# Two-layer graph attention network with normalised inputs and masked softmax

A Trainium2 kernel in raw Bass, and a series of changes to it. Each change is traced through the code, then its result is given.

The kernel runs two graph-attention layers over `B` batches, in phases `A`, `AB` and `B`, so that layer 0 of one batch can share a phase with layer 1 of the batch before it. SP loads `x_in` and the weights, stores results and issues the DMA transposes; GpSimd issues the adjacency loads and computes the normalisation factors; ScalarE, TensorE and VectorE do the activations, the products in PSUM, and the statistics and reductions. Adjacency chunk `q` goes in `CH` pieces `r`: `load_adj` fills `adj_rows[:, r, :]`, and `turn_mask` transposes that into slot `q % MSLOTS` of `mask`, which VectorE waits for at each chunk. All order between engines comes from explicit semaphores: `adj_loaded[r]` tells SP that a piece has landed, and `mask_in[r]` tells GpSimd and VectorE that it has been transposed.

## The inputs

The reference program's inputs, by name, type and shape:

~~~text
x: float32 [8, 2048, 256]
adj: int32 [8, 2048, 2048]
L0_gnn_W: float32 [256, 256]
L0_gnn_a_src: float32 [256]
L0_gnn_a_dst: float32 [256]
L1_gnn_W: float32 [256, 256]
L1_gnn_b: float32 [256]
L1_gnn_a: float32 [4, 128]
~~~

## The kernel

This version passes the check below. Parts that the changes do not touch are left out, as marked.

~~~python
import concourse.bass as bass
from concourse import mybir
from contextlib import ExitStack
def gat_two_layers(nc: bass.Bass, x_in: bass.AP, adj: bass.AP, W0: bass.AP, a0_src: bass.AP, a0_dst: bass.AP,
                   W1: bass.AP, b1: bass.AP, a1: bass.AP, out: bass.AP):
    fp32, bf16, fp16 = mybir.dt.float32, mybir.dt.bfloat16, mybir.dt.float16
    u8, i8, u32, fp8 = mybir.dt.uint8, mybir.dt.int8, mybir.dt.uint32, mybir.dt.float8e4
    ALU, ACT, AX = mybir.AluOpType, mybir.ActivationFunctionType, mybir.AxisListType
    B, N, F = x_in.shape
    P = 128
    KC = F // P
    NJ = N // P
    CH = 4
    NC = NJ // CH
    CI = CH * P
    H = a1.shape[0]
    C = F // H
    E0 = F + 2
    EH = C + 2
    E1 = H * EH
    HEADS = (1, H)
    COLS = (E0, E1)
    RING = 4
    JG = 4
    G = NJ // JG
    HG = H * G
    BRING = 4
    CRING = 2
    AB_GROUPS = [0, 1]
    B_GROUPS = [0, 1, 4, 7, 10, 13]
    LEAD = 4
    CF = C + 1
    NS, NN = 3 * CF, 2 * CF
    ROWS = CH
    LOW = 2.0 ** 11
    LEAKY = 0.2
    EPS = 1e-5
    TINY = 1.2e-38
    CHUNKS = B * NC
    UNITS = P // NJ
    XSLOTS = 2 * NC
    MSLOTS = NC + 2
# ... lines 43 to 51 left out
            eb = [("EB", h)] if do_b else []
            if not last:
                events += [a[0], a[1], g[0], g[1], a[2]] + load + [g[2], a[3], g[3]] + eb
            else:
                events += [a[0], a[1], a[2], a[3]] + ea + [g[0], g[1]] + load
                events += [g[2], g[3]] + x1 + eb
        return [e for e in events if e]
    def compared(kind):
        vec = {"A": [], "AB": AB_GROUPS, "B": B_GROUPS}[kind]
        return vec, [i for i in range(HG) if i not in vec]
    def vector_order(kind, events):
        work = [e for e in events if e[0] in ("A", "G", "X1")]
        own = compared(kind)[0]
        out_order = []
        for i, e in enumerate(work):
            nxt = work[i + 1] if i + 1 < len(work) else None
            if e[0] == "A":
                if nxt and nxt[0] == "G" and G * nxt[1] + nxt[2] not in own:
                    out_order += [("N", nxt[1], nxt[2]), e, ("S", nxt[1], nxt[2])]
                else:
                    out_order += [e]
            elif e[0] == "X1":
                out_order += [e]
            elif ("N", e[1], e[2]) not in out_order:
                out_order += [("C0", e[1], e[2])] if G * e[1] + e[2] in own else []
                out_order += [("N", e[1], e[2]), ("S", e[1], e[2])]
            if e[0] == "G" and e[1:] == (1, 0):
                out_order += [("MEAN",)]
        return out_order
    step_a = order(1, 0, 1)
    STEP_A_FIRST, STEP_A, STEP_A_END = step_a, step_a[:4] + [("X1", 1)] + step_a[4:], [("X1", 0)]
    STEP_AB, STEP_AB_NO_LOAD, STEP_B = order(1, 1, 1), order(1, 1, 0), order(0, 1, 0)
    NR = CRING
    ctx = ExitStack()
    with ctx:
        def sb(name, shape, dt=fp32):
            return ctx.enter_context(nc.sbuf_tensor(name, shape, dt))
        def pb(name, shape, dt=fp32):
            return ctx.enter_context(nc.psum_tensor(name, shape, dt))
        def sem(name):
            return ctx.enter_context(nc.semaphore(name))
        AT_TILES = max(BRING * 2 * JG * CI, NJ * E1 * 4)
        AT_C = AT_TILES + RING * CI * 4
        AT_NUMA = AT_C + CRING * JG * CI
        AT_NUMS = AT_NUMA + CH * (F + 1) * 4
        AT_NUMN = AT_NUMS + CH * NS * 4
        shared = sb("shared", [P, AT_NUMN + CH * NN * 4], u8)
        def part(at, size, dt):
            return shared[:, at:at + size].bitcast(dt)
        bits = part(0, BRING * 2 * JG * CI, fp8).rearrange("p (r t j i) -> p r t j i", r=BRING, t=2, j=JG // 2)
        tiles = part(AT_TILES, RING * CI * 4, fp32).rearrange("p (r i) -> p r i", r=RING)
        cmp = part(AT_C, CRING * JG * CI, i8).rearrange("p (r j i) -> p r j i", r=CRING, j=JG // 2)
        numA = part(AT_NUMA, CH * (F + 1) * 4, fp32).rearrange("p (k e) -> p k e", k=CH)
        numS = part(AT_NUMS, CH * NS * 4, fp32).rearrange("p (k e) -> p k e", k=CH)
        numN = part(AT_NUMN, CH * NN * 4, fp32).rearrange("p (k e) -> p k e", k=CH)
        S1 = part(0, NJ * E1 * 4, fp32).rearrange("p (j e) -> p j e", j=NJ)
        yT = part(AT_TILES, 2 * KC * CI * 4, fp32).rearrange("p (s k i) -> p s k i", s=2, k=KC)
        y = part(AT_C, 2 * CH * F * 4, fp32).rearrange("p (s k f) -> p s k f", s=2, k=CH)
        Wn = part(AT_TILES, 2 * KC * F * 4, fp32).rearrange("p (l k f) -> p l k f", l=2, k=KC)
        split = part(AT_NUMS, CH * H * CF * 4, fp32).rearrange("p (j e) -> p j e", e=CF)
        squares = part(AT_NUMS, KC * F * 4, fp32).rearrange("p (k f) -> p k f", k=KC)
        assert AT_C + 2 * CH * F * 4 <= AT_NUMS
        assert 2 * CI <= E1 * 4
        c0 = sb("c0", [P, JG // 2, 2 * CI], u8)
        mask = sb("mask", [P, MSLOTS, NJ // 2, 2 * CI], u8)
        xb = sb("xb", [P, XSLOTS, CH, F])
        S0 = sb("S0", [P, NJ, E0])
        Sw = sb("Sw", [P, NJ, H, 3, CF], bf16)
        Sv = sb("Sv", [P, NJ, H, 2, CF], fp16)
        Rb = sb("Rb", [P, H + 1, CI])
        adj_rows = sb("adj_rows", [P, ROWS, N], fp8)
        WT = [sb("WT0", [P, KC, E0]), sb("WT1", [P, KC, E1])]
        a_cols = sb("a_cols", [P, KC, 2 + 2 * H])
        b_col = sb("b_col", [P, KC])
        bias = sb("bias", [P, E1])
        ident = sb("ident", [P, P])
        mean_h = [sb("mean_h0", [P, E0]), sb("mean_h1", [P, E1])]
        ysum = sb("ysum", [P, 2, KC, NC])
        ysums = sb("ysums", [P, KC])
        stats = sb("stats", [P, 3, CH, 6])
        mv = sb("mv", [P, 3, CH, 2])
        var_eps = sb("var_eps", [P, 3, CH])
        neg_mean = sb("neg_mean", [P, 3, CH])
        half = sb("half", [P, CH])
        minus_half = sb("minus_half", [P, CH])
        minus_one = sb("minus_one", [P, CH])
        alone_now = sb("alone_now", [P, CH])
        rstd = sb("rstd", [P, 2, NC, CH])
        shift = sb("shift", [P, 2, NC, CH])
        w_norm = sb("w_norm", [P, KC])
        b_abs = sb("b_abs", [P, KC])
        f_bound = sb("f_bound", [P, KC])
        scale = sb("scale", [P, H])
        scale_inv = sb("scale_inv", [P, H])
        d_part = [sb("d_part0", [P, 1]), sb("d_part1", [P, H])]
        d_max = [sb("d_max0", [P, 1]), sb("d_max1", [P, H])]
        dd = [sb("dd0", [P, NJ, 1]), sb("dd1", [P, NJ, H])]
        ss = [sb("ss0", [P, NJ, 1]), sb("ss1", [P, NJ, H])]
        w = [sb("w0", [P, NJ, 1]), sb("w1", [P, NJ, H])]
        v = [sb("v0", [P, NJ, 1]), sb("v1", [P, NJ, H])]
        wv = sb("wv", [P, NJ, H])
        R = sb("R", [P, UNITS, NJ])
        R_rows = sb("R_rows", [UNITS * NJ, P])
        Rs = sb("Rs", [P, NJ, H])
        alone = sb("alone", [P, NC, CH])
        denA = sb("denA", [P, CH])
        denB = sb("denB", [P, CH])
        R_dram = nc.dram_tensor("R_dram", [B, UNITS, N], fp32, kind="Internal").ap()
        accA = pb("accA", [P, CH, 512])
        accB = pb("accB", [P, 3, 512])
        misc_ps = pb("misc_ps", [P, 512])
        S_AT = ((0, 0), (0, NS), (1, 0), (2, 0))
        N_AT = ((1, NS), (1, NS + NN), (2, NS), (2, NS + NN))
        def sums(kind, h):
            return accA if kind == "B" and h % 2 == 0 else accB
        names = """w_loaded consts prep_t prep_e bound setup x_loaded0 x_loaded1 x_loaded2 x_loaded3 adj0 adj1 adj2 adj3
            mask_in0 mask_in1 mask_in2 mask_in3
            stats_done0 stats_done1 mv_ready0 mv_ready1 ve_ready0 ve_ready1 rstd_ready0 rstd_ready1
            norm_ready0 norm_ready1 y_ready yt_turned yt_ready feat_done feat_moved0 feat_moved1
            chain exp_ready scaled hv_ready ones_ready s_made s_chain n_made n_high n_rest sw_ready sv_ready
            misc_done misc_used tile_ready tile_free c_ready c0_ready n_ready bits_ready bits_free
            a_moved a_den a_rec a_sum x1_ready mean_added b_moved b_sum b_den x2_ready
            out_done rows_out rb_in0 rb_in1 rb_in2 rb_in3 rb_in4 passed""".split()
        S = {n: sem(n) for n in names}
        x_loaded = [S[f"x_loaded{t}"] for t in range(NC)]
        adj_loaded = [S[f"adj{r}"] for r in range(ROWS)]
        mask_in = [S[f"mask_in{r}"] for r in range(ROWS)]
        rb_in = [S[f"rb_in{u}"] for u in range(H + 1)]
        def of_pair(w, first, count):
            return slice(2 * first + w, 2 * (first + count), 2)
        def heads_view(L, col):
            if L == 0:
                return S0[:, :, F + col:F + col + 1]
            return S1.rearrange("p j (h e) -> p j h e", h=H)[:, :, :, C + col]
        def layer_index(ph, L):
            return 2 * ph if L == 0 else 2 * ph - 1
        def compares_before(kind, n):
            if kind == "B":
                first = NC * (B - 1)
                return [len(ab) * first + len(b) * (n - (NC + first))
                        for ab, b in zip(compared("AB"), compared("B"))]
            return [len(ab) * (n - NC) for ab in compared("AB")]
        def misc_before_layer(kind, ph, L):
            if kind == "A":
                return 0
            return 6 * ph - 3 + (3 if L == 0 else 0)
        def compared_before(kind, n, h):
            own, theirs = [sum(i < G * h + G for i in part_) for part_ in compared(kind)[::-1]]
            before = compares_before(kind, n)
            return before[1] + own, before[0] + theirs
        def wait(eng, s, value):
            if not isinstance(value, int) or value > 0:
                eng.wait_ge(s, value)
        def wait_alone(eng, s, value):
            wait(eng, s, value)
            eng.sem_inc(S["passed"], 1)
        def phases_written_out(eng, features, steps, first_chunk):
            features("A", 0)
            first_chunk()
            steps("A", STEP_A_FIRST, 0, 0)
            for c in range(1, NC):
                steps("A", STEP_A, 0, c)
            steps("A", STEP_A_END, 0, NC - 1)
            for ph in range(1, B):
                features("AB", ph)
                for c in range(NC):
                    steps("AB", STEP_AB if ph < B - 1 or c < NC - 2 else STEP_AB_NO_LOAD, ph, c)
            features("B", B)
            for c in range(NC):
                steps("B", STEP_B, B, c)
        def phases(eng, features, steps, first_chunk=lambda: None):
            features("A", 0)
            first_chunk()
            steps("A", STEP_A_FIRST, 0, 0)
            with eng.Fori(1, NC) as c:
                steps("A", STEP_A, 0, c)
            steps("A", STEP_A_END, 0, NC - 1)
            with eng.Fori(1, B - 1) as ph:
                features("AB", ph)
                with eng.Fori(0, NC - 1) as c:
                    steps("AB", STEP_AB, ph, c)
                steps("AB", STEP_AB, ph, NC - 1)
            features("AB", B - 1)
            with eng.Fori(0, NC - 2) as c:
                steps("AB", STEP_AB, B - 1, c)
            steps("AB", STEP_AB_NO_LOAD, B - 1, NC - 2)
            steps("AB", STEP_AB_NO_LOAD, B - 1, NC - 1)
            features("B", B)
            with eng.Fori(0, NC) as c:
                steps("B", STEP_B, B, c)
        block = ctx.enter_context(nc.Block())
        @block.sync
        def _(sp):
            def load_x(m, t):
                return sp.dma_start(xb[:, m % XSLOTS, :, :].rearrange("p (t w) f -> p t (w f)", w=2),
                                    x_rows[m, :, :, :]).then_inc(x_loaded[t], 16)
            def turn_mask(q):
                for r in range(CH):
                    sp.wait_ge(adj_loaded[r], 16 * q + 16)
                    sp.dma_start_transpose(mask[:, q % MSLOTS, :, :].bitcast(bf16)[:, :, r * P:(r + 1) * P],
                                           adj_rows[:, r, :].bitcast(bf16)).then_inc(mask_in[r], 16)
            x_rows = x_in.rearrange("b (c t p w) f -> (b c) p t (w f)", t=CH // 2, p=P, w=2)
            out_rows = out.rearrange("b (c t p w) f -> (b c) p t (w f)", t=CH // 2, p=P, w=2)
            for L, Wd in enumerate((W0, W1)):
                sp.dma_start(Wn[:, L, :, :], Wd.rearrange("(k p) f -> p k f", p=P)).then_inc(S["w_loaded"], 16)
            sp.wait_ge(S["consts"], 1)
            with nc.allow_non_contiguous_dma("small vectors, once"):
                for col, a in enumerate((a0_dst, a0_src)):
                    sp.dma_start(a_cols[:, :, col], a.rearrange("(k p) -> p k", p=P)).then_inc(S["w_loaded"], 16)
                sp.dma_start(b_col[:, :], b1.rearrange("(k p) -> p k", p=P)).then_inc(S["w_loaded"], 16)
                for h in range(H):
                    p0, k = h * C % P, h * C // P
                    for which in range(2):
                        sp.dma_start(a_cols[p0:p0 + C, k, 2 + 2 * h + which],
                                     a1[h, (1 - which) * C:(2 - which) * C]).then_inc(S["w_loaded"], 16)
            sp.dma_start(bias[:, :].rearrange("p (h e) -> p h e", h=H)[:, :, 0:C],
                         b1.rearrange("(h c) -> h c", h=H).partition_broadcast(P)).then_inc(S["w_loaded"], 16)
            for m in range(XSLOTS):
                if m >= NC:
                    sp.wait_ge(x_loaded[m - NC], 16)
                load_x(m, m % NC)
            def store(m):
                sp.wait_ge(S["x2_ready"], H * m + (H + 1))
                sp.dma_start(out_rows[m, :, :, :],
                             xb[:, m % XSLOTS, :, :].rearrange("p (t w) f -> p t (w f)", w=2)).then_inc(S["out_done"], 16)
                sp.wait_ge(S["out_done"], 16 * m + 16)
            def store_rows(kind, ph, L):
                i, units = layer_index(ph, L), slice(H, H + 1) if L == 0 else slice(0, H)
                sp.wait_ge(S["misc_used"], misc_before_layer(kind, ph, L) + 3)
                sp.dma_start(R_dram[ph - L, units, :].rearrange("u (j p) -> (u j) p", p=P),
                             R_rows[units.start * NJ:units.stop * NJ, :]).then_inc(S["rows_out"], 16)
                sp.wait_ge(S["rows_out"], 16 * i + 16)
            def load_rb(b, c, u):
                sp.dma_start(Rb[:, u, :], R_dram[b, u, c * CI:(c + 1) * CI].partition_broadcast(P)).then_inc(rb_in[u], 16)
            def step(kind, ph, c):
                n = NC * ph + c
                if kind != "A" and c + 1 < NC:
                    for h in range(H):
                        on_act, on_dve = compared_before(kind, n, h)
                        sp.wait_ge(S["c_ready"], on_act)
                        sp.wait_ge(S["c0_ready"], on_dve)
                        load_rb(ph - 1, c + 1, h)
                        if h == H - 2 and kind != "B":
                            sp.wait_ge(S["tile_ready"], NJ * n + NJ)
                            load_rb(ph, c + 1, H)
                elif c + 1 < NC:
                    sp.wait_ge(S["tile_ready"], NJ * n + NJ)
                    load_rb(ph, c + 1, H)
                m = n - NC
                if kind != "A":
                    store(m)
                    if m + XSLOTS < CHUNKS:
                        load_x(m + XSLOTS, c)
                if m + MSLOTS < CHUNKS:
                    turn_mask(m + MSLOTS)
            turn_mask(0)
            for ph in range(B + 1):
                kind = "A" if ph == 0 else "AB" if ph < B else "B"
                if kind != "A":
                    store_rows(kind, ph, 1)
                    for h in range(H):
                        load_rb(ph - 1, 0, h)
                if kind != "B":
                    store_rows(kind, ph, 0)
                    load_rb(ph, 0, H)
                if kind == "A":
                    turn_mask(1)
                for c in range(NC):
                    step(kind, ph, c)
        @block.gpsimd
        def _(pool):
            adj_view = adj.rearrange("b (q t p w) n -> (b q) t w p n", t=CH // 2, p=P, w=2)
            def load_adj(q, r):
                wait(pool, mask_in[r], 16 * q)
                pool.dma_start(adj_rows[:, r, :], adj_view[q, r // 2, r % 2, :, :]).then_inc(adj_loaded[r], 16)
            pool.sem_inc(S["x1_ready"], 1)
            pool.sem_inc(S["norm_ready1"], 1)
            pool.sem_inc(S["x2_ready"], 1)
            pool.memset(a_cols[:, :, :], 0.0).then_inc(S["consts"], 1)
            for r in range(ROWS):
                load_adj(0, r)
            pool.memset(half[:, :], 0.5)
            pool.memset(minus_half[:, :], -0.5)
            pool.memset(minus_one[:, :], -1.0)
            pool.memset(R[:, :, :], 0.0)
            pool.memset(ident[:, :], 0.0).then_inc(S["consts"], 1)
            pool.wait_ge(S["consts"], 2)
            pool.affine_select(out=ident[:, :], in_=ident[:, :], compare_op=ALU.not_equal, fill=1.0, base=0,
                               pattern=[[-1, P]], channel_multiplier=1).then_inc(S["consts"], 1)
            pool.wait_ge(S["bound"], 1)
            pool.tensor_tensor(w_norm[:, :], w_norm[:, :], half[:, 0:KC], ALU.pow).then_inc(S["bound"], 1)
            pool.wait_ge(S["bound"], 4)
            pool.tensor_tensor(scale[:, :], scale_inv[:, :], minus_one[:, 0:H], ALU.pow).then_inc(S["bound"], 1)
            def norm(L, n, slot, place):
                mv_ready, ve_ready = S[f"mv_ready{L}"], S[f"ve_ready{L}"]
                rstd_ready, norm_ready = S[f"rstd_ready{L}"], S[f"norm_ready{L}"]
                if L == 0:
                    wait_alone(pool, norm_ready, n - 1)
                wait_alone(pool, mv_ready, n + 1)
                pool.tensor_scalar(var_eps[:, slot, :], mv[:, slot, :, 1], EPS, None, ALU.add)
                pool.tensor_scalar(neg_mean[:, slot, :], mv[:, slot, :, 0], -1.0, None, ALU.mult)\
                    .then_inc(ve_ready, 1)
                pool.wait_ge(ve_ready, n + 1)
                pool.tensor_tensor(rstd[:, L, place, :], var_eps[:, slot, :], minus_half[:, :], ALU.pow)\
                    .then_inc(rstd_ready, 1)
                pool.wait_ge(rstd_ready, n + 1)
                pool.tensor_tensor(shift[:, L, place, :], rstd[:, L, place, :], neg_mean[:, slot, :], ALU.mult)\
                    .then_inc(norm_ready, 1)
            def features(kind, ph):
                if kind == "A":
                    for t in range(NC):
                        norm(0, t, t % 2, t)
                    return
                if kind == "AB":
                    for t in range(NC):
                        norm(0, NC * ph + t, t % 2, t)
                wait_alone(pool, S["exp_ready"], 4 * ph)
                pool.tensor_tensor(v[1][:, :, :], v[1][:, :, :],
                                   scale[:, :].unsqueeze(1).to_broadcast([P, NJ, H]), ALU.mult)
                pool.tensor_tensor(Rs[:, :, :], R[:, 0:H, :].rearrange("p u j -> p j u"),
                                   scale_inv[:, :].unsqueeze(1).to_broadcast([P, NJ, H]), ALU.mult)\
                    .then_inc(S["scaled"], 1)
                wait_alone(pool, S["scaled"], ph)
                def raw_of(t):
                    return S1[:, CH * t:CH * t + CH, :].rearrange("p j (h e) -> p (j h) e", h=H)[:, :, 0:CF]
                def rest(t):
                    high = Sv[:, CH * t:CH * t + CH, :, 0, :].rearrange("p j h e -> p (j h) e")
                    wait_alone(pool, S["n_high"], NC * (ph - 1) + (t + 1))
                    pool.tensor_tensor(raw_of(t), raw_of(t), high, ALU.subtract).then_inc(S["n_rest"], 1)
                for t in range(NC):
                    wait_alone(pool, S["s_made"], NC * (ph - 1) + (t + 1))
                    vs = v[1][:, CH * t:CH * t + CH, :].rearrange("p j h -> p (j h)").unsqueeze(2)
                    pool.tensor_tensor(raw_of(t), raw_of(t), vs.to_broadcast([P, CH * H, CF]), ALU.mult)\
                        .then_inc(S["n_made"], 1)
                    if t:
                        rest(t - 1)
                rest(NC - 1)
            def steps(kind, events, ph, c):
                n = ph * NC + c
                for e in events:
                    if e[0] == "X1":
                        norm(1, n - e[1], 2, c - e[1])
                    elif e[0] == "EB":
                        h = e[1]
                        g = H * (n - NC) + h
                        xs = xb[:, (n + NC) % XSLOTS, :, h * C:(h + 1) * C]
                        ns, nn = numS[:, :, 0:CF], numN[:, :, 0:CF]
                        def done(i):
                            wait_alone(pool, S["b_sum"], 6 * g + (i + 1))
# ... lines 401 to 428 left out
            def first_chunk():
                for r in range(ROWS):
                    load_adj(1, r)
            phases_written_out(pool, features, steps, first_chunk)
        @block.scalar
        def _(act):
            act.sem_inc(S["a_moved"], 1)
            act.sem_inc(S["b_moved"], 1)
            for L in range(2):
                for k in range(KC):
                    i = 2 * (KC * L + k)
                    act.wait_ge(S["prep_t"], i + 1)
                    src = accA[:, 0, 0:F]
                    if L == 0:
                        nc.scalar.activation(WT[0][:, k, 0:F], src, ACT.Copy).then_inc(S["prep_e"], 1)
                    else:
                        nc.scalar.activation(WT[1][:, k, :].rearrange("p (h e) -> p h e", h=H)[:, :, 0:C],
                                             src.rearrange("p (h c) -> p h c", h=H), ACT.Copy)\
                            .then_inc(S["prep_e"], 1)
                    act.wait_ge(S["prep_t"], i + 2)
                    if L == 0:
                        nc.scalar.activation(WT[0][:, k, F:F + 2], accA[:, 1, 0:2], ACT.Copy)\
                            .then_inc(S["prep_e"], 1)
                    else:
                        nc.scalar.activation(WT[1][:, k, :].rearrange("p (h e) -> p h e", h=H)[:, :, C:C + 2],
                                             accA[:, 1, 0:2 * H].rearrange("p (h e) -> p h e", h=H), ACT.Copy)\
                            .then_inc(S["prep_e"], 1)
            act.wait_ge(S["prep_t"], 4 * KC + 1)
            nc.scalar.activation(bias[:, :].rearrange("p (h e) -> p h e", h=H)[:, :, C:C + 2],
                                 accA[:, 2, 0:2 * H].rearrange("p (h e) -> p h e", h=H), ACT.Copy)\
                .then_inc(S["prep_e"], 1)
            def move_rows(kind, ph, L):
                i = layer_index(ph, L)
                act.wait_ge(S["misc_done"], misc_before_layer(kind, ph, L) + 3)
                wait(act, S["rows_out"], 16 * i)
                nc.scalar.activation(R_rows[:, :], misc_ps[:, 0:P], ACT.Copy).then_inc(S["misc_used"], 1)
            def norm(ph, L, t, ks=range(CH)):
                f, s = NC * layer_index(ph, L) + t, t % 2
                wait(act, S["yt_turned"], f - 1)
                wait_alone(act, S[f"norm_ready{L}"], NC * (ph - L) + (t + 1 + L))
                for k in ks:
                    nc.scalar.activation(y[:, s, k, :], xb[:, (NC * (ph - L) + t) % XSLOTS, k, :], ACT.Relu,
                                         bias=shift[:, L, t, k:k + 1], scale=rstd[:, L, t, k:k + 1])\
                        .then_inc(S["y_ready"], 1)
            def features(kind, ph):
                def move_yt(L, t):
                    f, s = NC * layer_index(ph, L) + t, t % 2
                    act.wait_ge(S["yt_turned"], f + 1)
                    wait(act, S["feat_done"], CH * (f - 1))
                    for k in range(KC):
                        nc.scalar.activation(yT[:, s, k, :], accA[:, k, :], ACT.Copy,
                                             accum_out=ysum[:, L, k, t:t + 1]).then_inc(S["yt_ready"], 1)
                def move_features(t, ks):
                    for k in ks:
                        act.wait_ge(S["feat_done"], CH * (NC * layer_index(ph, 0) + t) + (k + 1))
                        nc.scalar.activation(S0[:, CH * t + k, :], accA[:, 2 + k % 2, 0:E0], ACT.Copy)\
                            .then_inc(S["feat_moved0"], 1)
                def exps(L):
                    i = layer_index(ph, L)
                    act.wait_ge(S["chain"], 4 * i + 4)
                    nc.scalar.activation(v[L][:, :, :], dd[L][:, :, :], ACT.Exp, scale=LEAKY)\
                        .then_inc(S["exp_ready"], 1)
                    if L == 1:
                        nc.scalar.activation(wv[:, :, :], dd[1][:, :, :], ACT.Exp)
                    nc.scalar.activation(w[L][:, :, :], dd[L][:, :, :], ACT.Exp, scale=1 - LEAKY)
                    units = slice(H, H + 1) if L == 0 else slice(0, H)
                    nc.scalar.activation(R[:, units, :].rearrange("p u j -> p j u"), ss[L][:, :, :], ACT.Exp,
                                         scale=-(1 - LEAKY)).then_inc(S["exp_ready"], 1)
                    act.wait_ge(S["exp_ready"], 2 * i + 2)
                def scale_features(t):
                    for j in range(CH * t, CH * t + CH):
                        nc.scalar.activation(S0[:, j, 0:F], S0[:, j, 0:F], ACT.Copy, scale=v[0][:, j, :])
                    js = slice(CH * t, CH * t + CH)
                    nc.scalar.activation(S0[:, js, F:F + 1], v[0][:, js, :], ACT.Copy).then_inc(S["hv_ready"], 1)
                def low(t):
                    act.wait_ge(S["n_rest"], NC * (ph - 1) + (t + 1))
                    nc.scalar.activation(Sv[:, CH * t:CH * t + CH, :, 1, :].rearrange("p j h e -> p (j h) e"),
                                         S1[:, CH * t:CH * t + CH, :]
                                         .rearrange("p j (h e) -> p (j h) e", h=H)[:, :, 0:CF],
                                         ACT.Copy, scale=LOW).then_inc(S["sv_ready"], 1)
                if kind != "A":
                    move_yt(1, 0)
                    wait(act, S["x1_ready"], NC * ph + 1)
                    norm(ph, 1, 1)
                    for t in range(1, NC):
# ... lines 514 to 555 left out
                def compare(i):
                    h, g, place = i // G, i % G, mine.index(i)
                    slot = place % CRING
                    if first_of[h] == i:
                        act.wait_ge(rb_in[h], 16 * (n - NC) + 16)
                    used = mine[place - CRING] if place >= CRING else mine[place - CRING] - HG
                    act.wait_ge(S["n_ready"], HG * (n - NC) + (NR + used + 1))
                    for jj in range(JG):
                        last = nc.scalar.activation(cmp[:, slot, jj // 2, of_pair(jj % 2, 0, CI)], Rb[:, h, :], ACT.Sign,
                                                    bias=w[1][:, JG * g + jj, h:h + 1], scale=-1.0)
                    last.then_inc(S["c_ready"], 1)
# ... lines 567 to 603 left out
        def _(pe):
            pe.wait_ge(S["consts"], 3)
            pe.wait_ge(S["w_loaded"], 16 * (6 + 2 * H))
            for L in range(2):
                acols = a_cols[:, :, 0:2] if L == 0 else a_cols[:, :, 2:2 + 2 * H]
                na = 2 * HEADS[L]
                for k in range(KC):
                    i = 2 * (KC * L + k)
                    wait(pe, S["prep_e"], i)
                    for o in range(KC):
                        last = nc.tensor.transpose(accA[:, 0, o * P:(o + 1) * P],
                                                   Wn[:, L, o, k * P:(k + 1) * P], ident[:, :])
                    last.then_inc(S["prep_t"], 1)
                    for o in range(KC):
                        last = nc.tensor.matmul(accA[:, 1, 0:na], Wn[:, L, o, k * P:(k + 1) * P],
                                                acols[:, o, :], start=o == 0, stop=o == KC - 1)
                    last.then_inc(S["prep_t"], 1)
            for o in range(KC):
                last = nc.tensor.matmul(accA[:, 2, 0:2 * H], b_col[:, o:o + 1].to_broadcast([P, P]),
                                        a_cols[:, o, 2:2 + 2 * H], start=o == 0, stop=o == KC - 1)
            last.then_inc(S["prep_t"], 1)
            pe.wait_ge(S["bound"], 3)
            for o in range(KC):
                last = nc.tensor.transpose(accA[:, 3, o * P:(o + 1) * P],
                                           f_bound[:, o:o + 1].to_broadcast([P, P]), ident[:, :])
            last.then_inc(S["prep_t"], 1)
            pe.wait_ge(S["prep_e"], 4 * KC + 1)
            def features(kind, ph):
                def turn_y(L, t):
                    f, s = NC * layer_index(ph, L) + t, t % 2
                    wait(pe, S["yt_ready"], 2 * f)
                    for k in range(CH):
                        pe.wait_ge(S["y_ready"], CH * f + (k + 1))
                        for kc in range(KC):
                            last = nc.tensor.transpose(accA[:, kc, k * P:(k + 1) * P],
                                                       y[:, s, k, kc * P:(kc + 1) * P], ident[:, :])
                    last.then_inc(S["yt_turned"], 1)
                def feats(L, t):
                    f, s = NC * layer_index(ph, L) + t, t % 2
                    pe.wait_ge(S["yt_ready"], 2 * f + 2)
                    for k in range(CH):
                        if L == 0 and kind == "AB" and CH * t + k < 2:
                            pe.wait_ge(S["feat_moved1"], CH * NC * ph + (k - 1))
                        elif CH * t + k >= 2:
                            pe.wait_ge(S[f"feat_moved{L}"], CH * NC * (ph - L) + (CH * t + k - 1))
                        for kc in range(KC):
                            last = nc.tensor.matmul(accA[:, 2 + k % 2, 0:COLS[L]], yT[:, s, kc, k * P:(k + 1) * P],
                                                    WT[L][:, kc, :], start=kc == 0, stop=kc == KC - 1)
                        last.then_inc(S["feat_done"], 1)
                def turn_max(L):
                    i, m = layer_index(ph, L), misc_before_layer(kind, ph, L)
                    pe.wait_ge(S["chain"], 4 * i + 1)
                    wait(pe, S["misc_used"], m)
                    for h in range(HEADS[L]):
                        last = nc.tensor.transpose(misc_ps[:, h * P:(h + 1) * P],
                                                   d_part[L][:, h:h + 1].to_broadcast([P, P]), ident[:, :])
                    last.then_inc(S["misc_done"], 1)
                def mean(L):
                    i, m = layer_index(ph, L), misc_before_layer(kind, ph, L)
                    pe.wait_ge(S["chain"], 4 * i + 2)
                    pe.wait_ge(S["misc_used"], m + 1)
                    for kc in range(KC):
                        last = nc.tensor.matmul(misc_ps[:, 0:COLS[L]], ysums[:, kc:kc + 1].to_broadcast([P, P]),
                                                WT[L][:, kc, :], start=kc == 0, stop=kc == KC - 1)
                    last.then_inc(S["misc_done"], 1)
                def turn_rows(L):
                    pe.wait_ge(S["exp_ready"], 2 * layer_index(ph, L) + 2)
                    pe.wait_ge(S["misc_used"], misc_before_layer(kind, ph, L) + 2)
                    nc.tensor.transpose(misc_ps[:, 0:P], R[:, :, :].rearrange("p u j -> p (u j)"), ident[:, :])\
                        .then_inc(S["misc_done"], 1)
# ... lines 674 to 743 left out
        def _(dve):
            dve.sem_inc(S["tile_free"], RING)
            dve.sem_inc(S["bits_free"], BRING)
            dve.sem_inc(S["n_ready"], NR)
            dve.wait_ge(S["w_loaded"], 16 * (6 + 2 * H))
            nc.vector.tensor_tensor(squares, Wn[:, 1, :, :], Wn[:, 1, :, :], ALU.mult).then_inc(S["setup"], 1)
            nc.vector.scalar_tensor_tensor(out=b_abs[:, :], in0=b_col[:, :], scalar=-1.0, in1=b_col[:, :],
                                           op0=ALU.mult, op1=ALU.max).then_inc(S["setup"], 1)
            dve.wait_ge(S["setup"], 2)
            nc.vector.tensor_reduce(w_norm[:, :], squares, AX.X, ALU.add).then_inc(S["bound"], 1)
            dve.wait_ge(S["bound"], 2)
            nc.vector.scalar_tensor_tensor(out=f_bound[:, :], in0=w_norm[:, :], scalar=float(F) ** 0.5,
                                           in1=b_abs[:, :], op0=ALU.mult, op1=ALU.add).then_inc(S["bound"], 1)
            dve.wait_ge(S["prep_t"], 4 * KC + 2)
            nc.vector.tensor_reduce(scale_inv[:, :], accA[:, 3, 0:F].rearrange("p (h c) -> p h c", h=H),
                                    AX.X, ALU.max).then_inc(S["setup"], 1)
            dve.wait_ge(S["setup"], 3)
            nc.vector.tensor_scalar(scale_inv[:, :], scale_inv[:, :], 1.0, 2.0 ** -14, ALU.max, ALU.mult)\
                .then_inc(S["bound"], 1)
            def mean_variance(L, n, slot, used):
                wait_alone(dve, S[f"norm_ready{L}"], used)
                for k in range(CH):
                    last = nc.vector.bn_stats(stats[:, slot, k, :], xb[:, n % XSLOTS, k, :])
                last.then_inc(S[f"stats_done{L}"], 1)
                wait_alone(dve, S[f"stats_done{L}"], n + 1)
                for k in range(CH):
                    last = nc.vector.bn_aggr(mv[:, slot, k, :], stats[:, slot, k, :])
                last.then_inc(S[f"mv_ready{L}"], 1)
            def features(kind, ph):
                def statistics0(t):
                    dve.wait_ge(x_loaded[t], 16 * ph + 16)
                    mean_variance(0, NC * ph + t, t % 2, NC * ph + t - 1)
                def move_features(t):
                    for k in range(CH):
                        g = CH * (NC * layer_index(ph, 1) + t) + k
                        dve.wait_ge(S["feat_done"], g + 1)
                        nc.vector.tensor_tensor(S1[:, CH * t + k, :], accA[:, 2 + k % 2, 0:E1], bias[:, :], ALU.add)\
                            .then_inc(S["feat_moved1"], 1)
                def maxima(L):
                    first = NC * layer_index(ph, L)
                    dve.wait_ge(S[f"feat_moved{L}"], CH * NC * (ph - L + 1))
                    nc.vector.tensor_reduce(d_part[L][:, :], heads_view(L, 0).rearrange("p j h -> p h j"),
                                            AX.X, ALU.max).then_inc(S["chain"], 1)
                    dve.wait_ge(S["yt_ready"], 2 * (first + NC))
                    if L == 0 and kind == "AB":
                        dve.wait_ge(S["misc_done"], misc_before_layer(kind, ph, 1) + 2)
                    nc.vector.tensor_reduce(ysums[:, :], ysum[:, L, :, :], AX.X, ALU.add).then_inc(S["chain"], 1)
# ... lines 791 to 804 left out
                def mean(L):
                    m = misc_before_layer(kind, ph, L)
                    dve.wait_ge(S["misc_done"], m + 2)
                    if L == 0:
                        nc.vector.tensor_scalar(mean_h[0][:, :], misc_ps[:, 0:E0], 1.0 / N, None, ALU.mult)\
                            .then_inc(S["misc_used"], 1)
                    else:
                        nc.vector.scalar_tensor_tensor(out=mean_h[1][:, :], in0=misc_ps[:, 0:E1], scalar=1.0 / N,
                                                       in1=bias[:, :], op0=ALU.mult, op1=ALU.add)\
                            .then_inc(S["misc_used"], 1)
# ... lines 815 to 840 left out
                def high(t):
                    dve.wait_ge(S["n_made"], NC * (ph - 1) + (t + 1))
                    nc.vector.tensor_copy(Sv[:, CH * t:CH * t + CH, :, 0, :].rearrange("p j h e -> p (j h) e"),
                                          S1[:, CH * t:CH * t + CH, :]
                                          .rearrange("p j (h e) -> p (j h) e", h=H)[:, :, 0:CF])\
                        .then_inc(S["n_high"], 1)
# ... lines 847 to 882 left out
            def steps(kind, events, ph, c):
# ... lines 884 to 886 left out
                for e in vector_order(kind, events):
                    if e[0] == "A":
                        j = e[1]
                        if j == 0:
                            dve.wait_ge(rb_in[H], 16 * n + 16)
                            for r in range(ROWS):
                                dve.wait_ge(mask_in[r], 16 * n + 16)
                        if j % 2 == 0:
                            dve.wait_ge(S["tile_free"], NJ * n + (j + 2))
# ... lines 896 to 964 left out
def kernel(x, adj, L0_gnn_W, L0_gnn_a_src, L0_gnn_a_dst, L1_gnn_W, L1_gnn_b, L1_gnn_a):
# ... lines 966 to 968 left out
    nc = bacc.Bacc("TRN2", target_bir_lowering=False, num_devices=1)
    given = dict(x=x, adj=adj, W0=L0_gnn_W, a0_src=L0_gnn_a_src, a0_dst=L0_gnn_a_dst,
                 W1=L1_gnn_W, b1=L1_gnn_b, a1=L1_gnn_a)
    arrays = {f"in_{name}": np.ascontiguousarray(a) for name, a in given.items()}
    args = [nc.dram_tensor(name, a.shape, mybir.dt.from_np(a.dtype), kind="ExternalInput").ap()
            for name, a in arrays.items()]
    out = nc.dram_tensor("out", arrays["in_x"].shape, mybir.dt.float32, kind="ExternalOutput").ap()
# ... lines 976 to 978 left out
~~~

## The check

Each version is built for the chip and then run in the instruction-level simulator with its race detector on. The run must end, and the outputs must be finite and agree with the reference within bounds. A version can fail by a data race (a PSUM bank conflict among them), a semaphore race, a deadlock, NaN or inf, wrong values, a read of memory that it has not written, or a refusal by the build. The simulator fills memory that was never written with NaN and refuses most reads of bytes that still belong to an earlier tile.

## Change 1, to the kernel above

~~~diff
--- before.py
+++ after.py
@@ -119,7 +119,6 @@
         Sw = sb("Sw", [P, NJ, H, 3, CF], bf16)
         Sv = sb("Sv", [P, NJ, H, 2, CF], fp16)
         Rb = sb("Rb", [P, H + 1, CI])
-        adj_rows = sb("adj_rows", [P, ROWS, N], fp8)
         WT = [sb("WT0", [P, KC, E0]), sb("WT1", [P, KC, E1])]
         a_cols = sb("a_cols", [P, KC, 2 + 2 * H])
         b_col = sb("b_col", [P, KC])
@@ -156,6 +155,7 @@
         alone = sb("alone", [P, NC, CH])
         denA = sb("denA", [P, CH])
         denB = sb("denB", [P, CH])
+        adj_bytes = nc.dram_tensor("adj_bytes", [CHUNKS, CH, P, N], fp8, kind="Internal").ap()
         R_dram = nc.dram_tensor("R_dram", [B, UNITS, N], fp32, kind="Internal").ap()
         accA = pb("accA", [P, CH, 512])
         accB = pb("accB", [P, 3, 512])
@@ -164,7 +164,7 @@
         N_AT = ((1, NS), (1, NS + NN), (2, NS), (2, NS + NN))
         def sums(kind, h):
             return accA if kind == "B" and h % 2 == 0 else accB
-        names = """w_loaded consts prep_t prep_e bound setup x_loaded0 x_loaded1 x_loaded2 x_loaded3 adj0 adj1 adj2 adj3
+        names = """w_loaded consts prep_t prep_e bound setup x_loaded0 x_loaded1 x_loaded2 x_loaded3 adj0 adj1 adj2 adj3 adj4 adj5 adj6 adj7
             mask_in0 mask_in1 mask_in2 mask_in3
             stats_done0 stats_done1 mv_ready0 mv_ready1 ve_ready0 ve_ready1 rstd_ready0 rstd_ready1
             norm_ready0 norm_ready1 y_ready yt_turned yt_ready feat_done feat_moved0 feat_moved1
@@ -249,7 +249,7 @@
                 for r in range(CH):
                     sp.wait_ge(adj_loaded[r], 16 * q + 16)
                     sp.dma_start_transpose(mask[:, q % MSLOTS, :, :].bitcast(bf16)[:, :, r * P:(r + 1) * P],
-                                           adj_rows[:, r, :].bitcast(bf16)).then_inc(mask_in[r], 16)
+                                           adj_bytes[q, r, :, :].bitcast(bf16)).then_inc(mask_in[r], 16)
             x_rows = x_in.rearrange("b (c t p w) f -> (b c) p t (w f)", t=CH // 2, p=P, w=2)
             out_rows = out.rearrange("b (c t p w) f -> (b c) p t (w f)", t=CH // 2, p=P, w=2)
             for L, Wd in enumerate((W0, W1)):
@@ -323,7 +323,7 @@
             adj_view = adj.rearrange("b (q t p w) n -> (b q) t w p n", t=CH // 2, p=P, w=2)
             def load_adj(q, r):
                 wait(pool, mask_in[r], 16 * q)
-                pool.dma_start(adj_rows[:, r, :], adj_view[q, r // 2, r % 2, :, :]).then_inc(adj_loaded[r], 16)
+                pool.dma_start(adj_bytes[q, r, :, :], adj_view[q, r // 2, r % 2, :, :]).then_inc(adj_loaded[r], 16)
             pool.sem_inc(S["x1_ready"], 1)
             pool.sem_inc(S["norm_ready1"], 1)
             pool.sem_inc(S["x2_ready"], 1)
~~~

The change replaces the SBUF buffer `adj_rows` with a DRAM tensor `adj_bytes` that has a place for every `q` and `r`, and adds the semaphore names `adj4` to `adj7`. Two things are to be checked: whether each transpose in `turn_mask` reads only bytes of `adj_bytes[q, r]` that `load_adj` has finished writing, and whether the wait on `mask_in[r]` keeps one load at a time on `adj_loaded[r]`.

`adj_bytes` has the shape `[CHUNKS, CH, P, N]`, so each pair of `q` and `r` has `P * N` bytes of its own. On Pool, `load_adj` writes `adj_bytes[q, r, :, :]` and adds 16 to `adj_loaded[r]`. On SP, `turn_mask` waits for `16 * q + 16` on that semaphore and transposes the same `adj_bytes[q, r, :, :]`. The Trainium skill's DMA page says that only the full 16 means all data has landed, so the read is safe if the loads of one `r` never overlap.

Load `q` waits for `16 * q` on `mask_in[r]`, the sum of transposes 0 to `q - 1`. SP issued transpose `q - 1` only after `adj_loaded[r]` reached `16 * q`, so load `q - 1` has landed before load `q` starts. For `q = 1`, the rise from 16 to 32 follows SP's wait for 16. Transpose `q` needs load `q`, so the transposes of one `r` do not overlap either.

The list `names` now holds 77 names, against the 256 on the core, of which some are reserved, and `range(ROWS)` still takes `adj0` to `adj3`.

Verdict: it passes the check.

Result: the version passed the check.

## Change 2, on top of change 1

~~~diff
--- before.py
+++ after.py
@@ -164,7 +164,7 @@
         N_AT = ((1, NS), (1, NS + NN), (2, NS), (2, NS + NN))
         def sums(kind, h):
             return accA if kind == "B" and h % 2 == 0 else accB
-        names = """w_loaded consts prep_t prep_e bound setup x_loaded0 x_loaded1 x_loaded2 x_loaded3 adj0 adj1 adj2 adj3 adj4 adj5 adj6 adj7
+        names = """w_loaded consts prep_t prep_e bound setup x_loaded0 x_loaded1 x_loaded2 x_loaded3 adj0 adj1 adj2 adj3
             mask_in0 mask_in1 mask_in2 mask_in3
             stats_done0 stats_done1 mv_ready0 mv_ready1 ve_ready0 ve_ready1 rstd_ready0 rstd_ready1
             norm_ready0 norm_ready1 y_ready yt_turned yt_ready feat_done feat_moved0 feat_moved1
@@ -322,7 +322,6 @@
         def _(pool):
             adj_view = adj.rearrange("b (q t p w) n -> (b q) t w p n", t=CH // 2, p=P, w=2)
             def load_adj(q, r):
-                wait(pool, mask_in[r], 16 * q)
                 pool.dma_start(adj_bytes[q, r, :, :], adj_view[q, r // 2, r % 2, :, :]).then_inc(adj_loaded[r], 16)
             pool.sem_inc(S["x1_ready"], 1)
             pool.sem_inc(S["norm_ready1"], 1)
~~~

The change removes the wait on `mask_in[r]` from `load_adj` and drops the semaphore names `adj4` to `adj7`. Two things are to be checked: whether each load into `adj_bytes[q, r]` has a place that no other load or transpose still needs, and whether `adj_loaded[r]` at `16 * q + 16` can be reached only when load `q` has landed in full.

`adj_bytes` has the shape `[CHUNKS, CH, P, N]`, and load `q` of piece `r` writes `adj_bytes[q, r, :, :]`. Two loads never share a byte, and transpose `q` reads only the place of its own load. The places hold without any wait.

`adj_loaded[r]` does not have one semaphore per `q`. Load 0 of `r = 0` takes `adj0` from 0 to 16, and `turn_mask(0)` on SP waits for 16. Pool then runs `features("A", 0)` and, in `first_chunk`, `load_adj(1, r)`, which takes `adj0` from 16 to 32. What Pool waits for between the two is `consts` and `bound` in the setup, and `norm_ready0`, `mv_ready0`, `ve_ready0` and `rstd_ready0` in `norm`; these count the setup and the statistics of `x_in`, not the transposes. Load 1 is therefore not ordered after SP's wait for 16.

Both loads can be in flight on `adj0`. The Trainium skill's DMA page says that early engine completions of a second DMA can fill the count of the first. The wait for 16 may pass on increments from both, and the transpose may read parts of `adj_bytes[0, 0]` that have not landed.

Verdict: it fails with a semaphore race.

Result: the version failed with a semaphore race.

~~~text
SemaphoreRace: Pool (I-940) increments semaphore 110:adj0 from 16 to 32 and is not ordered after SP (I-80)'s wait for it >= 16, which can be met by Pool (I-885) (incremented it to 16) and also by this update: on hardware the wait may pass after either.
~~~

## Change 3, on top of change 1

~~~diff
--- before.py
+++ after.py
@@ -174,7 +174,7 @@
             out_done rows_out rb_in0 rb_in1 rb_in2 rb_in3 rb_in4 passed""".split()
         S = {n: sem(n) for n in names}
         x_loaded = [S[f"x_loaded{t}"] for t in range(NC)]
-        adj_loaded = [S[f"adj{r}"] for r in range(ROWS)]
+        adj_loaded = [S[f"adj{r}"] for r in range(2 * ROWS)]
         mask_in = [S[f"mask_in{r}"] for r in range(ROWS)]
         rb_in = [S[f"rb_in{u}"] for u in range(H + 1)]
         def of_pair(w, first, count):
@@ -247,7 +247,7 @@
                                     x_rows[m, :, :, :]).then_inc(x_loaded[t], 16)
             def turn_mask(q):
                 for r in range(CH):
-                    sp.wait_ge(adj_loaded[r], 16 * q + 16)
+                    sp.wait_ge(adj_loaded[q % 2 * ROWS + r], 16 * (q // 2) + 16)
                     sp.dma_start_transpose(mask[:, q % MSLOTS, :, :].bitcast(bf16)[:, :, r * P:(r + 1) * P],
                                            adj_bytes[q, r, :, :].bitcast(bf16)).then_inc(mask_in[r], 16)
             x_rows = x_in.rearrange("b (c t p w) f -> (b c) p t (w f)", t=CH // 2, p=P, w=2)
@@ -322,8 +322,9 @@
         def _(pool):
             adj_view = adj.rearrange("b (q t p w) n -> (b q) t w p n", t=CH // 2, p=P, w=2)
             def load_adj(q, r):
-                wait(pool, mask_in[r], 16 * q)
-                pool.dma_start(adj_bytes[q, r, :, :], adj_view[q, r // 2, r % 2, :, :]).then_inc(adj_loaded[r], 16)
+                wait(pool, mask_in[r], 16 * (q - 1))
+                pool.dma_start(adj_bytes[q, r, :, :], adj_view[q, r // 2, r % 2, :, :])\
+                    .then_inc(adj_loaded[q % 2 * ROWS + r], 16)
             pool.sem_inc(S["x1_ready"], 1)
             pool.sem_inc(S["norm_ready1"], 1)
             pool.sem_inc(S["x2_ready"], 1)
~~~

The change gives even and odd `q` separate semaphores in `adj_loaded`, and lets `load_adj` wait for the transpose of `q - 2` instead of `q - 1`. Two things are to be checked: whether each semaphore of `adj_loaded` has at most one load in flight under the new wait on `mask_in[r]`, and whether `16 * (q // 2) + 16` is the count that load `q` completes.

Loads `q` and `q - 2` share the semaphore `adj_loaded[q % 2 * ROWS + r]`. Load `q` waits for `16 * (q - 1)` on `mask_in[r]`, a count that needs transpose `q - 2` to have been issued, and SP issues that one only after its wait for load `q - 2`. So each semaphore has one load in flight.

Loads 0, 2 and 4 bring their semaphore to 16, 32 and 48, and `16 * (q // 2) + 16` gives these values. The odd loads count alike, so this place holds.

`mask_in[r]` still has one semaphore for all `q`. Load 3 of `r = 0` waits for 32 on `mask_in[0]`, meant as transposes 0 and 1. Transpose 2 takes it from 32 to 48 and needs load 2, which waited for only 16. What SP waits for in `step` before `turn_mask(2)` is `tile_ready` at `NJ`, the count of chunk 0. Neither the completion of transpose 1 nor Pool's wait for 32 is on that path, so transposes 1 and 2 may both be counting when the wait passes.

Verdict: it fails with a semaphore race.

Result: the version failed with a semaphore race.

~~~text
SemaphoreRace: SP (I-102) increments semaphore 118:mask_in0 from 32 to 48 and is not ordered after Pool (I-953)'s wait for it >= 32, which can be met by SP (I-92) (incremented it to 32) and also by this update: on hardware the wait may pass after either.
~~~
